# A change to a kernel

A Trainium2 kernel in raw Bass. Each change is traced through the code before it is run; then its result is given, and at the end why.

## The inputs

From the reference program:

~~~python
kernel_name = 'mk_decoder_preln_d1_seqx_r8_495d3c'
~~~

The reference program's inputs, by name, type and shape:

~~~text
x: float32 [4, 256, 256]
ctx_512: float32 [4, 256, 64]
L0_attn_Wqkv: float32 [768, 256]
L0_attn_Wout: float32 [256, 256]
L0_xattn_Wq: float32 [64, 64]
L0_xattn_Wk: float32 [64, 64]
L0_xattn_gamma_raw: float32 []
L0_ffn_gate_w: float32 [256, 64]
L0_ffn_bias: float32 [64]
L0_ffn_w_gate: float32 [64, 256, 96]
L0_ffn_w_up: float32 [64, 256, 96]
L0_ffn_w_down: float32 [64, 96, 256]
L0_ffn_ws_gate: float32 [256, 96]
L0_ffn_ws_up: float32 [256, 96]
L0_ffn_ws_down: float32 [96, 256]
~~~

## The kernel

This version passes the check below. Parts that the changes do not touch are left out, as marked.

~~~python
from contextlib import ExitStack
import numpy as np
import concourse.bass as bass
from concourse import mybir
F32 = mybir.dt.float32
BF16 = mybir.dt.bfloat16
I32 = mybir.dt.int32
ALU = mybir.AluOpType
ACT = mybir.ActivationFunctionType
AX = mybir.AxisListType.X
P = 128
B, S, E = 4, 256, 256
T = B * S
NT = T // P
TPB = S // P
H, D = 16, 16
DC = 64
HC = 4
TOPA = max(1, int(S * 0.3))
NE, KE, FF = 64, 6, 96
NG, KG = 8, 4
CAP = 2 * (2 * 128 * KE // NE)
CP = 64
SCALE = 2.5
NP = NE // 2
EPG = 8
PPG = EPG // 2
NSM = NE // EPG
ROUTED = NT - TPB
RA = 8
RP = 16
CPG = EPG * CAP // P
NC = NSM * CPG
NX = 12
NY = 8
LAG = 10
NZ = 4
PIECES = [(t, slice(0, E)) for t in range(NT - 1)] + [(NT - 1, slice(0, E // 2)), (NT - 1, slice(E // 2, E))]
HOTTED = {PPG * (g - 3): g for g in range(3, NSM)}
MAPPED = {0: 2, **{p + 2: g for p, g in HOTTED.items()}}
INDEXED = {1: 2, **{p + 3: g for p, g in HOTTED.items()}}
WARM = (5, 10, 0, 8)
EPS = 1e-5
NEG = -1e30
V_TOKEN8, V_FAR, V_RANK, V_TILE8, V_TOKEN, V_WEIGHT = range(6)
TERMS_Q = (0, 0, 0, 1, 1, 2)
TERMS_K = (0, 1, 2, 0, 1, 0)
KT = len(TERMS_Q) * D
HPC = P // D
STEPS = [(step[:-1] if step[0] not in "FG" else step[0], int(step[-1] if step[0] not in "FG" else step[1:])) for step in """
# ... lines 51 to 58 left out
S_UNITS = [("S", 0, 0), ("S", 0, 1), ("S", 1, 0), ("S", 1, 1), ("S", 1, 2), ("S", 1, 3)]
T_UNITS = [("T", 1, 0), ("T", 0, 0), ("T", 0, 1), ("T", 1, 1), ("T", 0, 2), ("T", 0, 3)]
AREAS = {"gen": [], "proj": [], "unit": [], "out": []}
USES = {"A1b": ("gen", "xnT"), "A1d": ("gen", "v"), "D1a": ("gen", "aT"), "D1d": ("gen", "onT"), "D1e": ("gen", "att"),
        "D3a": ("gen", "x3T"), "D3b": ("gen", "lg"), "X0": ("proj", "QT"), "X1": ("proj", "KT"), "A1c": ("proj", "qk"), "D1b": ("proj", "otok"),
        "P": ("out", "pos")}
NORMS = []
# ... lines 66 to 76 left out
        AREAS["unit"] += [(T_UNITS[_n], _b - 1)] * (_b >= 1) + [(S_UNITS[_n], _b)] * (_b < B)
    if _st in ("Sa", "Sc"):
        AREAS["unit"] += [("sg" if _st == "Sa" else "sd", _b)]
AREAS["unit"] += [(_n, _i) for _n, _i in (("sg", 0), ("sd", 0), ("sg", 1)) if (_n, _i) not in AREAS["unit"]]
AREAS["out"] += [("pos", 1)]
AREAS["proj"] += [("sd", 1)]
def nth(area, name):
    return AREAS[area].index(name)
def decoder_kernel(nc, x, cosT, sinT, ctxT, wxT, wqkvT, woT, gamma, gate_w, bias, w_gu, w_dn, ws_gu, ws_dn, out):
    qk_dram = nc.dram_tensor("qk_parts", [B, 2, 3, P, TPB * S], BF16, kind="Internal").ap()
    x3_dram = nc.dram_tensor("moe_input", [T, E], F32, kind="Internal").ap()
    z_dram = nc.dram_tensor("expert_rows", [T * 8, E], F32, kind="Internal").ap()
    with ExitStack() as ctx:
        def sb(name, shape, dt=F32):
            return ctx.enter_context(nc.sbuf_tensor(name, shape, dt))
        def pb(name, shape):
            return ctx.enter_context(nc.psum_tensor(name, shape, F32))
        def sem(name):
            return ctx.enter_context(nc.semaphore(name))
# ... lines 96 to 100 left out
        ring_dn = sb("ring_dn", [P, RA, 2, E])
# ... lines 102 to 111 left out
        keep = sb("keep", [P, NT, NE])
# ... lines 113 to 119 left out
        ARENA = 32000
        arena = sb("arena", [P, ARENA])
        at = {"attention": 0, "moe": 0}
        def cut(phase, *shape, dt=F32):
            n = int(np.prod(shape))
            words = n if dt != BF16 else (n + 1) // 2
            a = arena[:, at[phase]:at[phase] + words]
            at[phase] += words
            if dt != F32:
                a = a.bitcast(dt)
            names = "abcde"[:len(shape)]
            if len(shape) > 1:
                a = a.rearrange(f"p ({' '.join(names)}) -> p {' '.join(names)}",
                                **{k: v for k, v in zip(names[1:], shape[1:])})
            return a
        AT = "attention"
        wqkv = cut(AT, 2, 3 * E)
        cosb = cut(AT, S)
        sinb = cut(AT, S)
        xn = cut(AT, 2, TPB, E)
        xnT = cut(AT, 2, 2, S)
        qkc = cut(AT, 4, S)
        qks = cut(AT, 4, S)
        parts = cut(AT, 3, 4, S, dt=BF16)
        qst1, kst1 = cut(AT, H, S, dt=BF16), cut(AT, H, S, dt=BF16)
        simS = cut(AT, NT, S)
        work = cut(AT, 2, S)
        wo = cut(AT, 2, E)
        masks = cut(AT, P, dt=BF16)
        sel = cut(AT, H, P, dt=BF16)
        late = ring[:, RA - 6:].rearrange("p r e c g f -> p (r e c g f)")[:, 0:H * S].bitcast(BF16).rearrange("p (a h s) -> p a h s", a=2, h=H)
        qst = [cut(AT, H, S, dt=BF16), qst1, late[:, 0]]
        kst = [cut(AT, H, S, dt=BF16), kst1, late[:, 1]]
# ... lines 153 to 168 left out
        MO = "moe"
# ... lines 170 to 208 left out
        at[MO] = base
        zin = cut(MO, NZ, KE, E)
        fin = cut(MO, NZ, E)
        unit = pb("unit", [P, 2, 1024])
        proj = pb("proj", [P, 1024])
        gen = pb("gen", [P, 512])
        outp = pb("outp", [P, 512])
        genb = gen[:, :].bitcast(BF16)
        x_in = [sem(f"x_in{b}") for b in range(B)]
        ctx_in, gamma_in, rope_in, wqkv_in, wo_in, moe_in = (sem(n) for n in ("ctx_in", "gamma_in", "rope_in", "wqkv_in", "wo_in", "moe_in"))
        parts_out = [[sem(f"parts_out{b}_{j}") for j in range(3)] for b in range(B)]
        stack_in = [sem(f"stack_in{b}") for b in range(B)]
        x3_out = sem("x3_out")
        z_zeroed = sem("z_zeroed")
        ring_in = [sem(f"ring_in{i}") for i in range(RP)]
        gathered = [sem(f"gathered{i}") for i in range(NX)]
        scattered = [sem(f"scattered{i}") for i in range(NY)]
        z_in = [sem(f"z_in{i}") for i in range(NZ)]
        out_done = [sem(f"out_done{i}") for i in range(NZ)]
        dve_step, act_step, pool_step = sem("dve_step"), sem("act_step"), sem("pool_step")
# ... lines 229 to 231 left out
        ident_ready, pads_ready, const_ready, order_ready, pick_ready, vals_init = (
            sem(n) for n in ("ident_ready", "pads_ready", "const_ready", "order_ready", "pick_ready", "vals_init"))
        zero_ready = sem("zero_ready")
        gamma_sig = sem("gamma_sig")
        var_ready, rstd_ready = sem("var_ready"), sem("rstd_ready")
        xn_ready, shuffled, sin_done, roped, part0, rest_ready, part1, part2 = (
            sem(n) for n in ("xn_ready", "shuffled", "sin_done", "roped", "part0", "rest_ready", "part1", "part2"))
# ... lines 239 to 249 left out
        def filled(eng, area, name):
            eng.wait_ge(full[area], nth(area, name) + 1)
        def emptied(eng, area, name):
            n = nth(area, name)
            if area == "unit":
                eng.wait_ge(free["unit"][n % 2], n // 2 + 1)
            else:
                eng.wait_ge(free[area], n + 1)
        def unit_free(name):
            return free["unit"][nth("unit", name) % 2]
        def unit_at(name):
            return unit[:, nth("unit", name) % 2, :]
        def gate_up_weights(p):
            s = p % RP
            return ring[:, s].rearrange("p e c g f -> p e c (g f)") if s < RA else ring2[:, s - RA]
        def down_weights(p):
            s = p % RP
            return ring_dn[:, s] if s < RA else ring2_dn[:, s - RA]
        def probs_at(key):
            return prob[:, T_UNITS.index(key), :]
        block = ctx.enter_context(nc.Block())
        @block.sync
        def _(sp):
# ... lines 273 to 281 left out
                sp.dma_start(res[:, TPB * b:TPB * b + TPB, :], xv[:, TPB * b:TPB * b + TPB, :]).then_inc(x_in[b], 16)
            sp.dma_start(wo, woT.rearrange("(c p) n -> p c n", p=P)).then_inc(wo_in, 16)
            sp.dma_start(gatew[:, :, :], gate_w.rearrange("(c p) n -> p c n", p=P)).then_inc(moe_in, 16)
            sp.dma_start(wsgu[:, :, :], ws_gu.rearrange("(c p) n -> p c n", p=P)).then_inc(moe_in, 16)
            sp.dma_start(wsdn[:, :], ws_dn).then_inc(moe_in, 16)
            sp.dma_start(biasb[:, :], bias.to_broadcast((P, NE))).then_inc(moe_in, 16)
            def ring_fill(p):
                sp.dma_start(gate_up_weights(p).rearrange("p e c n -> p (e c n)"), w_gu[p]).then_inc(ring_in[p % RP], 16)
                sp.dma_start(down_weights(p)[0:FF].rearrange("p e n -> p (e n)"), w_dn[p]).then_inc(ring_in[p % RP], 16)
            def store(b, j):
                sp.wait_ge((part0, part1, part2)[j], b + 1)
                sp.dma_start(qk_dram[b, :, j].rearrange("a p n -> p a n"), parts[:, j].rearrange("p (a c) s -> p a (c s)", a=2)).then_inc(parts_out[b][j], 16)
            def load(b, newest):
                sp.wait_ge(parts_out[b][newest], 16)
                for a, dst, terms in ((0, qst, TERMS_Q), (1, kst, TERMS_K)):
                    for n, m in ((0, 3), (3, 2), (5, 1)):
                        if max(terms[n:n + m]) != newest:
                            continue
                        to = dst[b % 3][n * D:(n + m) * D].rearrange("p h s -> p (h s)")
                        src = qk_dram[b, a].rearrange("j (d h) n -> (j d) (h n)", d=D)
                        if m > 1 and terms[n] == terms[n + 1]:
                            src = src[terms[n] * D:(terms[n] + 1) * D].unsqueeze(0).broadcast_to((m, D, H * S))
                        else:
                            src = src[terms[n] * D:(terms[n] + m) * D]
                        sp.dma_start(to, src).then_inc(stack_in[b], 16)
            later = {("A2d", 1): range(0, 1), ("A2d", 2): range(1, RA - 6), ("D3a", 1): range(RA - 6, RA), ("D3a", 3): range(RA, RP)}
            for stage, b in STEPS:
                if stage == "A2d":
                    if b >= 3:
                        filled(sp, "unit", (T_UNITS[-1], b - 3))
                    store(b, 0)
                    store(b, 1)
                    load(b, 0)
                    store(b, 2)
                    load(b, 1)
                    load(b, 2)
                    if b == 1:
                        sp.wait_ge(zero_ready, 1)
                        zv = z_dram.rearrange("(t p k) n -> t p k n", p=P, k=8)
                        for t in range(NT):
                            sp.dma_start(zv[t, :, 0:KE, :], zero[:, :].unsqueeze(1).broadcast_to((P, KE, E))).then_inc(z_zeroed, 16)
                if stage == "D3a":
                    sp.wait_ge(x3_ready, b + 1)
                    sp.dma_start(x3_dram.rearrange("(t p) e -> p t e", p=P)[:, TPB * b:TPB * b + TPB, :],
                                 x3[:, TPB * b:TPB * b + TPB, :]).then_inc(x3_out, 16)
                if (stage, b) == ("D3a", 1):
# ... lines 328 to 339 left out
            def rows_in(i):
                t, cols = PIECES[i]
                sp.dma_start(zin[:, i % NZ, :, cols], zv[t, :, 0:KE, cols]).then_inc(z_in[i % NZ], 16)
# ... lines 343 to 349 left out
            for s in range(NZ):
                sp.wait_ge(out_done[s], 16 * len(range(s, len(PIECES), NZ)))
        @block.tensor
        def _(pe):
            mm = nc.tensor.matmul
            def claim(area, name):
                n = nth(area, name)
                if area == "unit":
                    if n >= 2:
                        pe.wait_ge(free["unit"][n % 2], n // 2)
                elif n >= 1:
                    pe.wait_ge(free[area], n)
            def context_projection(m):
                claim("proj", ("QT", 0) if m == 0 else ("KT", 0))
                if m == 0:
                    pe.wait_ge(pads_ready, 1)
                    pe.wait_ge(ctx_in, 32)
                for n in range(2):
                    last = mm(proj[:, n * 512:(n + 1) * 512], wx[:, m, :], ctxs[:, n * 512:(n + 1) * 512], start=True, stop=True)
                last.then_inc(full["proj"], 1)
            def similarity():
                emptied(pe, "proj", ("KT", 0))
                for u in range(2):
                    for j in range(4):
                        t = 4 * u + j
                        b = t // TPB
                        last = mm(unit[:, u, j * S:(j + 1) * S], cq[:, t * P:(t + 1) * P], ck[:, b * S:(b + 1) * S], start=True, stop=True)
                    last.then_inc(full["unit"], 1)
            def transpose_norm(b):
                claim("gen", ("xnT", b))
                pe.wait_ge(ident_ready, 1)
                pe.wait_ge(xn_ready, b + 1)
                for c in range(2):
                    for t in range(TPB):
                        last = nc.tensor.transpose(gen[:, (2 * c + t) * P:(2 * c + t + 1) * P], xn[:, b % 2, t, c * P:(c + 1) * P], identf[:, :])
                last.then_inc(full["gen"], 1)
            def project_qk(b):
                emptied(pe, "gen", ("xnT", b))
                pe.wait_ge(wqkv_in, 16)
                claim("proj", ("qk", b))
                for m in range(4):
                    for c in range(2):
                        last = mm(proj[:, m * S:(m + 1) * S], wqkv[:, c, m * P:(m + 1) * P], xnT[:, b % 2, c, :], start=(c == 0), stop=(c == 1))
                last.then_inc(full["proj"], 1)
            def project_v(b):
                claim("gen", ("v", b))
                for t in range(TPB):
                    for c in range(2):
                        last = mm(gen[:, t * E:(t + 1) * E], xnT[:, b % 2, c, t * P:(t + 1) * P], wqkv[:, c, 2 * E:3 * E], start=(c == 0), stop=(c == 1))
                last.then_inc(full["gen"], 1)
            def s_unit(b, key):
                _, t, u = key
                claim("unit", (key, b))
                n = P * (t + 1)
                for j in range(1024 // n):
                    h = 1024 // n * u + j
                    area = unit_at((key, b))[:, j * n:(j + 1) * n]
                    mm(area, qst[b % 3][0:KT, h, t * P:(t + 1) * P], kst[b % 3][0:KT, h, 0:n], start=True, stop=False)
                    last = mm(area[:, n - P:n], identb[:, :], masks, start=False, stop=True)
                last.then_inc(full["unit"], 1)
            def t_unit(b, key):
                _, kt, u = key
                claim("unit", (key, b))
                w = S - kt * P
                for j in range(1024 // w):
                    h = 1024 // w * u + j
                    area = unit_at((key, b))[:, j * w:(j + 1) * w]
                    mm(area, kst[b % 3][0:KT, h, kt * P:(kt + 1) * P], qst[b % 3][0:KT, h, kt * P:S], start=True, stop=False)
                    last = mm(area, sel[:, h, :], nmT[:, kt * P:S], start=False, stop=True)
                last.then_inc(full["unit"], 1)
            def pv(b, hg):
                key0, key1 = ("T", 0, hg), ("T", 1, hg // 2)
                order = T_UNITS
                pe.wait_ge(prob_ready, 6 * b + max(order.index(key0), order.index(key1)) + 1)
                if hg % 2 == 0:
                    claim("out", (hg // 2, b))
# ... lines 426 to 435 left out
            def shifts_turned(b):
                if b >= 1:
                    claim("gen", ("mT", b - 1))
                    pe.wait_ge(shift_ready, b)
                    for t in range(TPB):
                        last = nc.tensor.transpose(genb[:, t * P:(t + 1) * P], nmp[:, t, :], identb[:, :])
                    last.then_inc(full["gen"], 1)
                else:
                    pe.wait_ge(const_ready, 1)
            def units(n):
                def step(b):
                    if n == 0 and b >= 1:
                        emptied(pe, "gen", ("mT", b - 1))
                    if n == 0 and b < B:
                        pe.wait_ge(stack_in[b], 16 * 6)
                    if b >= 1:
                        t_unit(b - 1, T_UNITS[n])
                    if b < B:
                        s_unit(b, S_UNITS[n])
                    if b >= 1 and n >= 3:
                        pv(b - 1, n - 3)
                return step
            def last_outputs(b):
                if b >= 1:
                    pv(b - 1, 3)
            def adjacency_turned(b):
                claim("gen", ("aT", b))
                pe.wait_ge(adj_row, b + 1)
                for i in range(TPB):
                    for j in range(TPB):
                        last = nc.tensor.transpose(gen[:, i * S + j * P:i * S + (j + 1) * P], adj[:, TPB * b + j, i * P:(i + 1) * P], identf[:, :])
                last.then_inc(full["gen"], 1)
            def heads_by_token(b):
                claim("proj", ("otok", b))
                emptied(pe, "out", (1, b))
                for t in range(TPB):
                    for hg in range(4):
                        last = nc.tensor.transpose(proj[:, (4 * t + hg) * P:(4 * t + hg + 1) * P], oT[:, hg, t * P:(t + 1) * P], identf[:, :])
                last.then_inc(full["proj"], 1)
            def heads_by_dim(b):
                claim("gen", ("onT", b))
                emptied(pe, "proj", ("otok", b))
                for c in range(2):
                    for t in range(TPB):
                        last = nc.tensor.transpose(gen[:, (2 * c + t) * P:(2 * c + t + 1) * P], otok[:, t, c * P:(c + 1) * P], identf[:, :])
                last.then_inc(full["gen"], 1)
            def project_out(b):
                claim("gen", ("att", b))
                emptied(pe, "gen", ("onT", b))
                pe.wait_ge(wo_in, 16)
                for t in range(TPB):
                    for c in range(2):
                        last = mm(gen[:, t * E:(t + 1) * E], onT[:, c, t * P:(t + 1) * P], wo[:, c, :], start=(c == 0), stop=(c == 1))
                last.then_inc(full["gen"], 1)
            def transpose_x3(b):
                claim("gen", ("x3T", b))
                pe.wait_ge(x3_ready, b + 1)
                for c in range(2):
                    for t in range(TPB):
                        last = nc.tensor.transpose(gen[:, (2 * c + t) * P:(2 * c + t + 1) * P], x3[:, TPB * b + t, c * P:(c + 1) * P], identf[:, :])
                last.then_inc(full["gen"], 1)
            def router(b):
                claim("gen", ("lg", b))
                emptied(pe, "gen", ("x3T", b))
                pe.wait_ge(moe_in, 64)
                for t in range(TPB):
                    for c in range(2):
                        g = TPB * b + t
                        last = mm(gen[:, t * NE:(t + 1) * NE], x3T[:, c, g * P:(g + 1) * P], gatew[:, c, :], start=(c == 0), stop=(c == 1))
                last.then_inc(full["gen"], 1)
            def shared_in(n):
                claim("unit", ("sg", n))
                emptied(pe, "gen", ("x3T", 2 * n + 1))
                for g in range(2):
                    for c in range(2):
                        last = mm(unit_at(("sg", n))[0:FF, g * 512:(g + 1) * 512], wsgu[:, c, g * FF:(g + 1) * FF], x3T[:, c, n * 512:(n + 1) * 512], start=(c == 0), stop=(c == 1))
                last.then_inc(full["unit"], 1)
            def shared_out(n):
                area, to = (("unit", unit_at(("sd", 0))), ("proj", proj))[n]
                claim(area, ("sd", n))
                emptied(pe, "unit", ("sg", n))
                for j in range(4):
                    t = 4 * n + j
                    last = mm(to[:, j * E:(j + 1) * E], hsh[0:FF, t * P:(t + 1) * P], wsdn[:, :], start=True, stop=True)
                last.then_inc(full[area], 1)
            def positions(n):
                claim("out", ("pos", n))
                pe.wait_ge(sel_ready, n + 1)
                pe.wait_ge(order_ready, 1)
                pe.wait_ge(pick_ready, 1)
                sf = selb.rearrange("p t e -> p (t e)")
                t0, t1 = ((0, ROUTED), (ROUTED, NT))[n]
                for j in range(t1):
                    last = mm(outp[:, t0 * NE:t1 * NE], ones[:, :] if j else tri[:, :], sf[:, (NT - 1 - j + t0) * NE:(NT - 1 - j + t1) * NE], start=(j == 0), stop=(j == t1 - 1))
                last.then_inc(full["out"], 1)
            def keep_clock(n):
                for _ in range(n):
                    mm(proj[:, 0:448], ones[:, :], selb.rearrange("p t e -> p (t e)")[:, 0:448], start=True, stop=True)
# ... lines 534 to 555 left out
            def tokens_in(k):
                pe.wait_ge(gathered[k % NX], 16 * (k // NX + 1))
                if k >= 2:
                    pe.wait_ge(xt_free, k - 1)
                for c in range(2):
                    last = nc.tensor.transpose(unit[:, 0, (k % 2) * 512 + c * P:(k % 2) * 512 + (c + 1) * P], xg[:, k % NX, c * P:(c + 1) * P], identf[:, :])
                last.then_inc(xt_full, 1)
# ... lines 563 to 576 left out
            def hidden(p):
                pe.wait_ge(hid_ready, p + 1)
                if p >= 1:
                    pe.wait_ge(ht_free, p)
                nc.tensor.transpose(outp[0:FF, 0:P], hid[:, p % 2, :], identf[:, :]).then_inc(ht_full, 1)
            def down(p):
                pe.wait_ge(ht_free, p + 1)
                if p >= 2:
                    pe.wait_ge(y_free, p - 1)
                for e in range(2):
                    last = mm(proj[CP * e:CP * e + CP, (p % 2) * 512:(p % 2) * 512 + E], hidT[:, p % 2, CP * e:CP * (e + 1)],
                              down_weights(p)[:, e, :], start=True, stop=True, tile_position=(0, CP * e))
                last.then_inc(y_full, 1)
# ... lines 590 to 623 left out
        def _(sc):
            steps = [0]
            act_fn = nc.scalar.activation
            def link(ins):
                steps[0] += 1
                ins.then_inc(act_step, 1)
                sc.wait_ge(act_step, steps[0])
            def copy_ctx(name, dst):
                filled(sc, "proj", (name, 0))
                nc.scalar.copy(dst, proj[:, :]).then_inc(free["proj"], 1)
            def similarity():
                sc.wait_ge(gamma_in, 16)
                act_fn(gam[:, 1:2], gam[:, 0:1], ACT.Sigmoid).then_inc(gamma_sig, 1)
                for u in range(2):
                    filled(sc, "unit", ("sim", u))
                    nc.scalar.copy(simS[:, 4 * u:4 * u + 4, :].rearrange("p t s -> p (t s)"), unit[:, u, :]).then_inc(sim_ready, 1)
                    act_fn(adj[:, 4 * u:4 * u + 4, :].rearrange("p t s -> p (t s)"), unit[:, u, :], ACT.Sigmoid,
                           scale=1.0 / (HC * (DC // HC) ** 0.5)).then_inc(free["unit"][u], 1)
            def norm_dims(b):
                filled(sc, "gen", ("xnT", b))
                nc.scalar.copy(xnT[:, b % 2].rearrange("p c s -> p (c s)"), gen[:, :]).then_inc(free["gen"], 1)
            def values(b):
                filled(sc, "gen", ("v", b))
                if b == 0:
                    sc.wait_ge(pads_ready, 2)
                if b >= 3:
                    filled(sc, "out", (1, b - 3))
                nc.scalar.copy(vaug[:, b % 3, :, :, 0:D], gen[:, :].rearrange("p (t h d) -> p t h d", t=TPB, h=H)).then_inc(free["gen"], 1)
            def first_part(b):
                sc.wait_ge(roped, b + 1)
                if b >= 1:
                    for j in range(3):
                        sc.wait_ge(parts_out[b - 1][j], 16)
                nc.scalar.copy(parts[:, 0], qkc).then_inc(part0, 1)
            def second_part(b):
                sc.wait_ge(rest_ready, b + 1)
                nc.scalar.copy(parts[:, 1], qkc).then_inc(part1, 1)
            def head_outputs(b, half):
                filled(sc, "out", (half, b))
                if b >= 1:
                    filled(sc, "proj", ("otok", b - 1))
                nc.scalar.copy(oT[:, 2 * half:2 * half + 2, :].rearrange("p g s -> p (g s)"), outp[:, :]).then_inc(free["out"], 1)
            def exponentials(n):
                def step(m):
                    if m == 0:
                        return
# ... lines 670 to 680 left out
            def last_outputs(m):
                if m >= 1:
                    head_outputs(m - 1, 1)
            def output_dims(b):
                filled(sc, "gen", ("onT", b))
                nc.scalar.copy(onT.rearrange("p c s -> p (c s)"), gen[:, :]).then_inc(free["gen"], 1)
            def x3_dims(b):
                filled(sc, "gen", ("x3T", b))
                nc.scalar.copy(x3T[:, :, b * S:(b + 1) * S], gen[:, :].rearrange("p (c s) -> p c s", c=2)).then_inc(free["gen"], 1)
            def logits(b):
                filled(sc, "gen", ("lg", b))
                nc.scalar.copy(logit[:, TPB * b:TPB * b + TPB, :], gen[:, 0:TPB * NE].rearrange("p (t e) -> p t e", t=TPB)).then_inc(free["gen"], 1)
            def scores(n):
                tiles = slice(*((0, ROUTED), (ROUTED, NT))[n])
                if n == 0:
                    filled(sc, "gen", ("v", B - 1))
                emptied(sc, "gen", ("lg", (ROUTED // TPB - 1, B - 1)[n]))
                act_fn(score[:, tiles, :], logit[:, tiles, :], ACT.Sigmoid).then_inc(score_ready, 1)
            def shared_silu(n):
                filled(sc, "unit", ("sg", n))
                act_fn(ssh[0:FF, n * 512:(n + 1) * 512], unit_at(("sg", n))[0:FF, 0:512], ACT.Silu).then_inc(sh_act, 1)
            def slot_infos(g):
                if g >= 2:
                    sc.wait_ge(index_ready, g - 1)
                    sc.wait_ge(token_ready, g - 1)
                sc.wait_ge(chunk_full if g == 0 else info_full, g + 1)
                nc.scalar.copy(infoc[:, g % 2].rearrange("p j v -> p (j v)"), gen[:, PPG * 8:PPG * 8 + CPG * 2]).then_inc(chunk_free, 1)
                if g == 0:
                    sc.wait_ge(info_full, 1)
# ... lines 710 to 724 left out
            for p in range(NP + 3):
                if 0 <= p - 1 < NP:
                    q = p - 1
                    sc.wait_ge(gu_full, q + 1)
                    if q >= 2:
                        sc.wait_ge(hid_ready, q - 1)
                    act_fn(act[:, q % 2, :], unit[:, 1, (q % 2) * 512:(q % 2) * 512 + FF], ACT.Silu).then_inc(act_ready, 1)
                if 0 <= p - 3 < NP:
                    q = p - 3
# ... lines 734 to 741 left out
        def _(gp):
            steps = [0]
            def link(ins):
                steps[0] += 1
                ins.then_inc(pool_step, 1)
                gp.wait_ge(pool_step, steps[0])
            pool = nc.gpsimd
            link(pool.memset(cexp[:, 0:1], -0.5))
            link(pool.memset(identf[:, :], 0.0))
            pool.affine_select(out=identf[:, :], in_=identf[:, :], compare_op=ALU.not_equal, fill=1.0,
                               base=0, pattern=[[-1, P]], channel_multiplier=1).then_inc(ident_ready, 1)
            gp.wait_ge(ident_ready, 1)
            def inverse_root(kind, b):
                gp.wait_ge(var_ready, NORMS.index((kind, b)) + 1)
                if NORMS.index((kind, b)):
                    gp.wait_ge(rstd_ready, NORMS.index((kind, b)))
                k = int(kind[2]) - 1
                link(pool.tensor_scalar(srs[:, :], mv[:, k, :, 1], EPS, None, ALU.add))
                end = pool.tensor_tensor(rstd[:, k, :], srs[:, :], cexp[:, 0:1].broadcast_to((P, TPB)), ALU.pow)
                if kind == "ln2":
                    link(end)
                    end = pool.tensor_scalar(rstd[:, k, :], rstd[:, k, :], gam[:, 2:3], None, ALU.mult)
                end.then_inc(rstd_ready, 1)
# ... lines 765 to 777 left out
            def gamma_constants():
                gp.wait_ge(gamma_sig, 1)
                link(pool.tensor_scalar(gam[:, 2:3], gam[:, 1:2], -1.0, 1.0, ALU.mult, ALU.add))
                link(pool.tensor_scalar(gam[:, 3:4], gam[:, 1:2], 0.5, None, ALU.mult))
                for u in range(2):
                    emptied(gp, "unit", ("sim", u))
                    half = adj[:, 4 * u:4 * u + 4, :].rearrange("p t s -> p (t s)")
                    pool.tensor_scalar(half, half, gam[:, 3:4], None, ALU.mult).then_inc(adj_half, 1)
                pool.memset(zero[:, :], 0.0).then_inc(zero_ready, 1)
            def moe_constants():
                link(pool.memset(tri[:, :], 1.0))
                link(pool.affine_select(out=tri[:, :], in_=tri[:, :], compare_op=ALU.is_ge, fill=0.0, base=-1,
                                        pattern=[[1, P]], channel_multiplier=-1))
                link(pool.memset(ones[:, :], 1.0))
                link(pool.iota(iotac[:, :, :], pattern=[[1, CAP], [0, NT]], base=-CP, channel_multiplier=0, allow_small_or_imprecise_dtypes=True))
                link(pool.memset(keep[:, :, :], 1.0))
                link(pool.memset(keep[:, :, 0:1], 0.0))
                pool.memset(ring_dn[FF:P].rearrange("p a e n -> p (a e n)"), 0.0).then_inc(order_ready, 1)
                gp.wait_ge(order_ready, 1)
            def times_sin(b):
                if b == 0:
                    return
                gp.wait_ge(shuffled, b)
                pool.tensor_tensor(qks, qks, sinb.unsqueeze(1).broadcast_to((P, 4, S)), ALU.mult).then_inc(sin_done, 1)
            def rope_sum(b):
                if b >= 1:
                    gp.wait_ge(sin_done, b + 1)
                    emptied(gp, "proj", ("qk", b))
                    pool.tensor_tensor(qkc, qkc, qks, ALU.add).then_inc(roped, 1)
            def first_rest(b):
                if b >= 1:
                    gp.wait_ge(part0, b + 1)
                    pool.tensor_tensor(qkc, qkc, parts[:, 0], ALU.subtract).then_inc(rest_ready, 1)
            def third_part(b):
                if b >= 1:
                    gp.wait_ge(part1, b + 1)
                    pool.tensor_tensor(parts[:, 2], qkc, parts[:, 1], ALU.subtract).then_inc(part2, 1)
                if b == 1:
                    gamma_constants()
                if b == 2:
                    moe_constants()
            def norm1(b):
                inverse_root("ln1", b)
                if b == 0:
                    constants()
            def causal(n):
                def step(m):
                    if m == 0:
                        return
                    key = T_UNITS[n]
                    emptied(gp, "unit", (key, m - 1))
                    w = S - key[1] * P
                    v = prob[:, n, :].rearrange("p (h q) -> p h q", q=w)[:, :, 0:P]
                    pool.affine_select(out=v, in_=v, compare_op=ALU.is_ge, fill=0.0, base=0,
                                       pattern=[[0, 1024 // w], [1, P]], channel_multiplier=-1).then_inc(prob_ready, 1)
                return step
            def routing_constants(_):
                filled(gp, "gen", ("v", B - 1))
                for j in range(3):
                    gp.wait_ge(parts_out[B - 1][j], 16)
                filled(gp, "unit", (T_UNITS[-1], 1))
                link(pool.memset(gsum, NEG))
                link(pool.memset(gpick, NEG))
                link(pool.memset(epick, 3 * NEG))
                link(pool.memset(cand[:, :, NE:], 3 * NEG))
                pool.memset(selb[:, 0:NT - 1, :], 0.0).then_inc(pick_ready, 1)
                gp.wait_ge(pick_ready, 1)
                link(pool.memset(vals.rearrange("p t e v -> p (t e v)"), -16.0 * T))
                for col, step, first in ((V_TOKEN8, 8, 0), (V_TOKEN, 1, 0), (V_TILE8, 0, 8 * P)):
                    end = pool.iota(vals[:, :, :, col], pattern=[[first, NT], [0, NE]], base=0,
                                    channel_multiplier=step, allow_small_or_imprecise_dtypes=True)
                    if col != V_TILE8:
                        link(end)
                end.then_inc(vals_init, 1)
            run = {"V": routing_constants, "A1a": norm1, "A2a": times_sin, "A2b": rope_sum, "A2c": first_rest, "A2d": third_part,
                   "D1e": lambda b: inverse_root("ln2", b), "D2": lambda b: inverse_root("ln3", b), **{f"U{n}": causal(n) for n in range(6)}}
            for stage, b in STEPS:
                if stage in run:
                    run[stage](b)
            gp.wait_ge(x3_ready, B)
            emptied(gp, "gen", ("onT", B - 1))
            filled(gp, "gen", ("att", B - 1))
# ... lines 860 to 863 left out
            def gather(k):
                gp.wait_ge(token_ready, k // CPG + 1)
                if k >= NX:
                    gp.wait_ge(xt_full, k - NX + 1)
                pool.indirect_dma_start(out=xg[:, k % NX, :], out_offset=None, in_=x3_dram,
                                        in_offset=bass.IndirectOffsetOnAxis(ap=toki[:, k:k + 1], axis=0)).then_inc(gathered[k % NX], 16)
            def scatter(p):
                gp.wait_ge(y_free, p + 1)
                pool.indirect_dma_start(out=z_dram, out_offset=bass.IndirectOffsetOnAxis(ap=rowi[:, p:p + 1], axis=0),
                                        in_=yrow[:, p % NY, :], in_offset=None, bounds_check=T * 8 - 1,
                                        oob_is_err=False).then_inc(scattered[p % NY], 16)
            gp.wait_ge(x3_out, 16 * B)
            gp.wait_ge(z_zeroed, 16 * NT)
            for p in range(NP + LAG):
                if p < NP and p % PPG < CPG:
# ... lines 879 to 882 left out
        def _(ve):
            steps = [0]
            v = nc.vector
            def mark(ins):
                steps[0] += 1
                ins.then_inc(dve_step, 1)
                return steps[0]
            def need(n):
                ve.wait_ge(dve_step, n)
            def link(ins):
                need(mark(ins))
# ... lines 894 to 924 left out
            def fill(n):
                for _ in range(n):
                    at_tile[0] = max(at_tile[0], next(filler))
            def stats(kind, b, src):
                k = int(kind[2]) - 1
                if NORMS.index((kind, b)):
                    ve.wait_ge(var_ready, NORMS.index((kind, b)))
                ends = [mark(v.bn_stats(st6[:, t, :], src[:, t, :])) for t in range(TPB)]
                for t in range(TPB):
                    need(ends[t])
                    ins = v.bn_aggr(mv[:, k, t, :], st6[:, t, :])
                ins.then_inc(var_ready, 1)
            def normalise(dst, src, kind, b):
                k = int(kind[2]) - 1
                ve.wait_ge(rstd_ready, NORMS.index((kind, b)) + 1)
                for t in range(TPB):
                    ins = v.tensor_scalar(dst[:, t, :], src[:, t, :], mv[:, k, t, 0:1], rstd[:, k, t:t + 1], ALU.subtract, ALU.mult)
                return ins
            def pads():
                v.memset(ctxs[DC:P, :], 0.0)
                v.memset(wx[DC:P, :, :], 0.0)
                v.memset(wx[0:DC, :, DC:P], 0.0).then_inc(pads_ready, 1)
            def value_pads():
                link(v.memset(vaug.rearrange("p a t h d -> p (a t h d)"), 0.0))
                v.memset(vaug[:, :, :, :, D:D + 1].rearrange("p a t h o -> p (a t h) o"), 1.0).then_inc(pads_ready, 1)
            def rows_of(b):
                return res[:, TPB * b:TPB * b + TPB, :]
            def adj_of(b):
                return adj[:, TPB * b:TPB * b + TPB, :]
            def norm1_stats(b):
                ve.wait_ge(x_in[b], 16)
                if b >= 1:
                    ve.wait_ge(xn_ready, b)
                stats("ln1", b, rows_of(b))
            def norm1(b):
                if b >= 2:
                    filled(ve, "gen", ("xnT", b - 2))
                normalise(xn[:, b % 2], rows_of(b), "ln1", b).then_inc(xn_ready, 1)
                if b == 0:
                    value_pads()
            def rope_products(b):
                filled(ve, "proj", ("qk", b))
                ve.wait_ge(rope_in, 32)
                if b >= 1:
                    ve.wait_ge(part2, b)
                pv = proj[:, :].rearrange("p (m s) -> p m s", m=4)
                ins = v.stream_shuffle(qks.rearrange("p m s -> p (m s)"), proj[:, :], [i ^ HPC for i in range(32)])
                if b == 0:
                    done = mark(ins)
                else:
                    ins.then_inc(shuffled, 1)
                v.tensor_tensor(qkc, pv, cosb.unsqueeze(1).broadcast_to((P, 4, S)), ALU.mult).then_inc(free["proj"], 1)
                if b == 0:
                    need(done)
                    v.tensor_tensor(qks, qks, sinb.unsqueeze(1).broadcast_to((P, 4, S)), ALU.mult).then_inc(sin_done, 1)
            def rope_sum(b):
                if b >= 1:
                    return
                ve.wait_ge(sin_done, b + 1)
                emptied(ve, "proj", ("qk", b))
                v.tensor_tensor(qkc, qkc, qks, ALU.add).then_inc(roped, 1)
            def first_rest(b):
                if b == 0:
                    ve.wait_ge(part0, 1)
                    v.tensor_tensor(qkc, qkc, parts[:, 0], ALU.subtract).then_inc(rest_ready, 1)
            def third_part(b):
                if b == 0:
                    ve.wait_ge(part1, 1)
                    v.tensor_tensor(parts[:, 2], qkc, parts[:, 1], ALU.subtract).then_inc(part2, 1)
            def shifts_turned(b):
                if b >= 1:
                    filled(ve, "gen", ("mT", b - 1))
                    if b >= 2:
                        filled(ve, "unit", (T_UNITS[-1], b - 2))
                    v.tensor_copy(nmT, genb[:, 0:S]).then_inc(free["gen"], 1)
            def maxima(i):
                def step(b):
                    if b == B:
                        return
                    key = S_UNITS[i]
                    _, t, u = key
                    n = P * (t + 1)
                    c = 1024 // n
                    filled(ve, "unit", (key, b))
                    v.tensor_reduce(nmax[:, t, c * u:c * u + c], unit_at((key, b)).rearrange("p (h k) -> p h k", k=n), axis=AX,
                                    op=ALU.max, negate=True).then_inc(unit_free((key, b)), 1)
                return step
            def shift_parts(b):
                if b == B:
                    return
                emptied(ve, "unit", (S_UNITS[-1], b))
                emptied(ve, "unit", (S_UNITS[-2], b))
                if b >= 1:
                    filled(ve, "gen", ("mT", b - 1))
                link(v.tensor_copy(nmp[:, :, 0:H], nmax))
                link(v.tensor_tensor(nmr, nmax, nmp[:, :, 0:H], ALU.subtract))
                link(v.tensor_copy(nmp[:, :, H:2 * H], nmr))
                v.tensor_tensor(nmp[:, :, 2 * H:3 * H], nmr, nmp[:, :, H:2 * H], ALU.subtract).then_inc(shift_ready, 1)
            def add_transposed(b):
                filled(ve, "gen", ("aT", b))
                v.tensor_tensor(adj_of(b), adj_of(b), gen[:, :].rearrange("p (t e) -> p t e", t=TPB), ALU.add).then_inc(free["gen"], 1)
            def head_average(b):
                filled(ve, "proj", ("otok", b))
                ov = proj[:, :].rearrange("p (t h d) -> p t h d", t=TPB, d=32)
                link(v.reciprocal(rec, ov[:, :, :, D]))
                if b >= 1:
                    filled(ve, "gen", ("onT", b - 1))
                v.tensor_tensor(otok.rearrange("p t (h d) -> p t h d", d=D), ov[:, :, :, 0:D],
                                rec.unsqueeze(3).broadcast_to((P, TPB, H, D)), ALU.mult).then_inc(free["proj"], 1)
            def attention_residual(b):
                filled(ve, "gen", ("att", b))
                v.tensor_tensor(rows_of(b), rows_of(b), gen[:, :].rearrange("p (t e) -> p t e", t=TPB), ALU.add).then_inc(free["gen"], 1)
                emptied(ve, "gen", ("att", b))
                stats("ln2", b, rows_of(b))
            def mixing(b):
                link(normalise(mix, rows_of(b), "ln2", b))
                link(v.tensor_tensor(mix, mix, adj_of(b), ALU.add))
                link(v.tensor_tensor(rows_of(b), rows_of(b), mix, ALU.add))
                stats("ln3", b, rows_of(b))
            def moe_input(b):
                normalise(x3[:, TPB * b:TPB * b + TPB, :], rows_of(b), "ln3", b).then_inc(x3_ready, 1)
            def routing(n):
                t0, t1 = ((0, ROUTED), (ROUTED, NT))[n]
                nt = t1 - t0
                ts = slice(t0, t1)
                gs = slice(t0 * NG, t1 * NG)
                if n == 0:
                    for j in range(3):
                        ve.wait_ge(parts_out[B - 1][j], 16)
                    filled(ve, "gen", ("v", B - 1))
                    ve.wait_ge(pick_ready, 1)
                ve.wait_ge(score_ready, n + 1)
                done = mark(v.tensor_tensor(sbias[:, ts], score[:, ts], biasb[:, :].unsqueeze(1).broadcast_to((P, nt, NE)), ALU.add))
                yield
                g8 = sbias[:, ts].rearrange("p t (g j) -> p (t g) j", j=NE // NG)
                need(done)
                hi = mark(v.tensor_tensor(hi1[:, gs], g8[:, :, 0:4], g8[:, :, 4:8], ALU.max))
                yield
# ... lines 1063 to 1158 left out
            def route_some(n):
                for _ in range(n):
                    next(routed, None)
            def shared_hidden(n):
                ve.wait_ge(sh_act, n + 1)
                cols = slice(n * 512, (n + 1) * 512)
                v.tensor_tensor(hsh[0:FF, cols], ssh[0:FF, cols], unit_at(("sg", n))[0:FF, 512:1024], ALU.mult).then_inc(unit_free(("sg", n)), 1)
            def shared_add(n):
                area, of = (("unit", unit_at(("sd", 0))), ("proj", proj[:, :]))[n]
                filled(ve, area, ("sd", n))
                r = res[:, 4 * n:4 * n + 4, :].rearrange("p t e -> p (t e)")
                v.tensor_tensor(r, r, of, ALU.add).then_inc(free["proj"] if n else unit_free(("sd", 0)), 1)
            def one_hot(g, half):
                if g >= 2:
                    ve.wait_ge(info_full, g - 1)
                n = EPG // 2
                e0 = EPG * g + n * half
                v.tensor_tensor(hotbuf[:, g % 2, n * half:n * (half + 1)], slot[:, e0:e0 + n, :].unsqueeze(2).broadcast_to((P, n, CAP, NT)),
                                iotac[:, :, :].unsqueeze(1).broadcast_to((P, n, CAP, NT)), ALU.is_equal).then_inc(hot_ready, 1)
            def chunk_tokens(g):
                ve.wait_ge(chunk_free, g + 1)
                o = g % 2
                v.scalar_tensor_tensor(toki[:, CPG * g:CPG * (g + 1)], infoc[:, o, :, 0], 0.125, infoc[:, o, :, 1], ALU.mult, ALU.add).then_inc(token_ready, 1)
            def indices(g):
                ve.wait_ge(info_free, g + 1)
                o = g % 2
                cols = slice(PPG * g, PPG * (g + 1))
                if g >= 2:
                    ve.wait_ge(index_ready, g)
                done = mark(v.reduce_sum(rowf[:, o], info[:, o, :, V_TOKEN8:V_TILE8 + 1], axis=AX))
                v.reduce_sum(wslot[:, cols], info[:, o, :, V_WEIGHT:V_WEIGHT + 3], axis=AX)
                need(done)
                v.tensor_scalar(rowi[:, cols], rowf[:, o], 16.0 * T - 1.0, None, ALU.add).then_inc(index_ready, 1)
# ... lines 1192 to 1260 left out
def rope_tables():
    inv = 1.0 / np.float32(10000.0) ** (np.arange(0, D, 2, dtype=np.float32) / np.float32(D))
    ang = np.outer(np.arange(S, dtype=np.float32), inv.astype(np.float32)).astype(np.float32)
    ang = np.concatenate([ang, ang], axis=-1).T
    sign = np.where(np.arange(D) % 2 == 0, -1.0, 1.0).astype(np.float32)[:, None]
    cos, sin = np.cos(ang).astype(np.float32), (np.sin(ang) * sign).astype(np.float32)
    return np.repeat(cos, HPC, axis=0), np.repeat(sin, HPC, axis=0)
def kernel(x, ctx_512, L0_attn_Wqkv, L0_attn_Wout, L0_xattn_Wq, L0_xattn_Wk, L0_xattn_gamma_raw, L0_ffn_gate_w, L0_ffn_bias,
# ... lines 1269 to 1294 left out
    for name, arr in ins.items():
        arr = _np.ascontiguousarray(arr)
        arrays[f"in_{name}"] = arr
        args.append(nc.dram_tensor(f"in_{name}", arr.shape, _mybir.dt.from_np(arr.dtype), kind="ExternalInput").ap())
    args.append(nc.dram_tensor("out_0", (T, E), _mybir.dt.float32, kind="ExternalOutput").ap())
# ... lines 1300 to 1303 left out
~~~

## The check

Each version is built for the chip and then run in the instruction-level simulator with its race detector on. The run must end, and the outputs must be finite and agree with the reference within bounds. A version can fail by a data race, a semaphore race, a deadlock, NaN or inf, wrong values, a read of memory that it has not written, or a refusal by the build. The simulator fills memory that was never written with NaN and refuses most reads of bytes that still belong to an earlier tile.

## Change 1, to the kernel above

~~~diff
--- before.py
+++ after.py
@@ -83,7 +83,6 @@
 def nth(area, name):
     return AREAS[area].index(name)
 def decoder_kernel(nc, x, cosT, sinT, ctxT, wxT, wqkvT, woT, gamma, gate_w, bias, w_gu, w_dn, ws_gu, ws_dn, out):
-    qk_dram = nc.dram_tensor("qk_parts", [B, 2, 3, P, TPB * S], BF16, kind="Internal").ap()
     x3_dram = nc.dram_tensor("moe_input", [T, E], F32, kind="Internal").ap()
     z_dram = nc.dram_tensor("expert_rows", [T * 8, E], F32, kind="Internal").ap()
     with ExitStack() as ctx:
@@ -140,7 +139,8 @@
         xnT = cut(AT, 2, 2, S)
         qkc = cut(AT, 4, S)
         qks = cut(AT, 4, S)
-        parts = cut(AT, 3, 4, S, dt=BF16)
+        parts = [cut(AT, 3, 4, S, dt=BF16),
+                 ring_dn[:, RA - 6:].rearrange("p r e n -> p (r e n)")[:, 0:6 * S].bitcast(BF16).rearrange("p (j a s) -> p j a s", j=3, a=4)]
         qst1, kst1 = cut(AT, H, S, dt=BF16), cut(AT, H, S, dt=BF16)
         simS = cut(AT, NT, S)
         work = cut(AT, 2, S)
@@ -216,7 +216,6 @@
         genb = gen[:, :].bitcast(BF16)
         x_in = [sem(f"x_in{b}") for b in range(B)]
         ctx_in, gamma_in, rope_in, wqkv_in, wo_in, moe_in = (sem(n) for n in ("ctx_in", "gamma_in", "rope_in", "wqkv_in", "wo_in", "moe_in"))
-        parts_out = [[sem(f"parts_out{b}_{j}") for j in range(3)] for b in range(B)]
         stack_in = [sem(f"stack_in{b}") for b in range(B)]
         x3_out = sem("x3_out")
         z_zeroed = sem("z_zeroed")
@@ -288,34 +287,22 @@
             def ring_fill(p):
                 sp.dma_start(gate_up_weights(p).rearrange("p e c n -> p (e c n)"), w_gu[p]).then_inc(ring_in[p % RP], 16)
                 sp.dma_start(down_weights(p)[0:FF].rearrange("p e n -> p (e n)"), w_dn[p]).then_inc(ring_in[p % RP], 16)
-            def store(b, j):
+            def stack(b, j):
                 sp.wait_ge((part0, part1, part2)[j], b + 1)
-                sp.dma_start(qk_dram[b, :, j].rearrange("a p n -> p a n"), parts[:, j].rearrange("p (a c) s -> p a (c s)", a=2)).then_inc(parts_out[b][j], 16)
-            def load(b, newest):
-                sp.wait_ge(parts_out[b][newest], 16)
                 for a, dst, terms in ((0, qst, TERMS_Q), (1, kst, TERMS_K)):
-                    for n, m in ((0, 3), (3, 2), (5, 1)):
-                        if max(terms[n:n + m]) != newest:
-                            continue
-                        to = dst[b % 3][n * D:(n + m) * D].rearrange("p h s -> p (h s)")
-                        src = qk_dram[b, a].rearrange("j (d h) n -> (j d) (h n)", d=D)
-                        if m > 1 and terms[n] == terms[n + 1]:
-                            src = src[terms[n] * D:(terms[n] + 1) * D].unsqueeze(0).broadcast_to((m, D, H * S))
-                        else:
-                            src = src[terms[n] * D:(terms[n] + m) * D]
-                        sp.dma_start(to, src).then_inc(stack_in[b], 16)
+                    src = parts[b % 2][:, j, 2 * a:2 * a + 2, :].rearrange("p c s -> p (c s)")
+                    for n, term in enumerate(terms):
+                        if term == j:
+                            to = dst[b % 3][n * D:(n + 1) * D].rearrange("p (g c) s -> p g (c s)", c=2)
+                            sp.dma_start(to, src).then_inc(stack_in[b], 16)
             later = {("A2d", 1): range(0, 1), ("A2d", 2): range(1, RA - 6), ("D3a", 1): range(RA - 6, RA), ("D3a", 3): range(RA, RP)}
             for stage, b in STEPS:
                 if stage == "A2d":
                     if b >= 3:
                         filled(sp, "unit", (T_UNITS[-1], b - 3))
-                    store(b, 0)
-                    store(b, 1)
-                    load(b, 0)
-                    store(b, 2)
-                    load(b, 1)
-                    load(b, 2)
-                    if b == 1:
+                    for j in range(3):
+                        stack(b, j)
+                    if b == B - 1:
                         sp.wait_ge(zero_ready, 1)
                         zv = z_dram.rearrange("(t p k) n -> t p k n", p=P, k=8)
                         for t in range(NT):
@@ -447,7 +434,7 @@
                     if n == 0 and b >= 1:
                         emptied(pe, "gen", ("mT", b - 1))
                     if n == 0 and b < B:
-                        pe.wait_ge(stack_in[b], 16 * 6)
+                        pe.wait_ge(stack_in[b], 16 * 2 * len(TERMS_Q))
                     if b >= 1:
                         t_unit(b - 1, T_UNITS[n])
                     if b < B:
@@ -651,13 +638,12 @@
                 nc.scalar.copy(vaug[:, b % 3, :, :, 0:D], gen[:, :].rearrange("p (t h d) -> p t h d", t=TPB, h=H)).then_inc(free["gen"], 1)
             def first_part(b):
                 sc.wait_ge(roped, b + 1)
-                if b >= 1:
-                    for j in range(3):
-                        sc.wait_ge(parts_out[b - 1][j], 16)
-                nc.scalar.copy(parts[:, 0], qkc).then_inc(part0, 1)
+                if b >= 2:
+                    sc.wait_ge(stack_in[b - 2], 16 * 2 * len(TERMS_Q))
+                nc.scalar.copy(parts[b % 2][:, 0], qkc).then_inc(part0, 1)
             def second_part(b):
                 sc.wait_ge(rest_ready, b + 1)
-                nc.scalar.copy(parts[:, 1], qkc).then_inc(part1, 1)
+                nc.scalar.copy(parts[b % 2][:, 1], qkc).then_inc(part1, 1)
             def head_outputs(b, half):
                 filled(sc, "out", (half, b))
                 if b >= 1:
@@ -791,8 +777,7 @@
                 link(pool.memset(ones[:, :], 1.0))
                 link(pool.iota(iotac[:, :, :], pattern=[[1, CAP], [0, NT]], base=-CP, channel_multiplier=0, allow_small_or_imprecise_dtypes=True))
                 link(pool.memset(keep[:, :, :], 1.0))
-                link(pool.memset(keep[:, :, 0:1], 0.0))
-                pool.memset(ring_dn[FF:P].rearrange("p a e n -> p (a e n)"), 0.0).then_inc(order_ready, 1)
+                pool.memset(keep[:, :, 0:1], 0.0).then_inc(order_ready, 1)
                 gp.wait_ge(order_ready, 1)
             def times_sin(b):
                 if b == 0:
@@ -807,11 +792,11 @@
             def first_rest(b):
                 if b >= 1:
                     gp.wait_ge(part0, b + 1)
-                    pool.tensor_tensor(qkc, qkc, parts[:, 0], ALU.subtract).then_inc(rest_ready, 1)
+                    pool.tensor_tensor(qkc, qkc, parts[b % 2][:, 0], ALU.subtract).then_inc(rest_ready, 1)
             def third_part(b):
                 if b >= 1:
                     gp.wait_ge(part1, b + 1)
-                    pool.tensor_tensor(parts[:, 2], qkc, parts[:, 1], ALU.subtract).then_inc(part2, 1)
+                    pool.tensor_tensor(parts[b % 2][:, 2], qkc, parts[b % 2][:, 1], ALU.subtract).then_inc(part2, 1)
                 if b == 1:
                     gamma_constants()
                 if b == 2:
@@ -833,10 +818,10 @@
                 return step
             def routing_constants(_):
                 filled(gp, "gen", ("v", B - 1))
-                for j in range(3):
-                    gp.wait_ge(parts_out[B - 1][j], 16)
+                gp.wait_ge(stack_in[B - 1], 16 * 2 * len(TERMS_Q))
                 filled(gp, "unit", (T_UNITS[-1], 1))
                 link(pool.memset(gsum, NEG))
+                link(pool.memset(ring_dn[FF:P].rearrange("p a e n -> p (a e n)"), 0.0))
                 link(pool.memset(gpick, NEG))
                 link(pool.memset(epick, 3 * NEG))
                 link(pool.memset(cand[:, :, NE:], 3 * NEG))
@@ -986,11 +971,11 @@
             def first_rest(b):
                 if b == 0:
                     ve.wait_ge(part0, 1)
-                    v.tensor_tensor(qkc, qkc, parts[:, 0], ALU.subtract).then_inc(rest_ready, 1)
+                    v.tensor_tensor(qkc, qkc, parts[b % 2][:, 0], ALU.subtract).then_inc(rest_ready, 1)
             def third_part(b):
                 if b == 0:
                     ve.wait_ge(part1, 1)
-                    v.tensor_tensor(parts[:, 2], qkc, parts[:, 1], ALU.subtract).then_inc(part2, 1)
+                    v.tensor_tensor(parts[b % 2][:, 2], qkc, parts[b % 2][:, 1], ALU.subtract).then_inc(part2, 1)
             def shifts_turned(b):
                 if b >= 1:
                     filled(ve, "gen", ("mT", b - 1))
@@ -1049,8 +1034,7 @@
                 ts = slice(t0, t1)
                 gs = slice(t0 * NG, t1 * NG)
                 if n == 0:
-                    for j in range(3):
-                        ve.wait_ge(parts_out[B - 1][j], 16)
+                    ve.wait_ge(stack_in[B - 1], 16 * 2 * len(TERMS_Q))
                     filled(ve, "gen", ("v", B - 1))
                     ve.wait_ge(pick_ready, 1)
                 ve.wait_ge(score_ready, n + 1)
~~~

### Trace

1. Hunks in order.
- `qk_dram` goes.
- `parts` becomes a list: an arena cut, and a view of `ring_dn[:, RA - 6:]`.
- `parts_out` goes.
- `store`/`load` become `stack`, SBUF to SBUF, onto `stack_in[b]`.
- The z zeroing moves from b == 1 to b == B - 1.
- The PE wait becomes `16 * 2 * len(TERMS_Q)`.
- `first_part` waits `stack_in[b - 2]`; `second_part` indexes `parts[b % 2]`.
- The `ring_dn` pad memset moves from `moe_constants` to `routing_constants`; `order_ready` moves to the `keep` memset.
- Pool and Vector `first_rest`/`third_part` index `parts[b % 2]`.
- `routing_constants` and `routing` wait `stack_in[B - 1]`.

2. Shape of the new buffer. `ring_dn` is [128, 8, 2, 256], so one slot is 512 words. `RA - 6` is 2, and `0:6 * S` is 1536 words, exactly slots 2, 3 and 4. As BF16 that is 3072 = 3 × 4 × 256 elements, matching `(j a s)`. The arena cut keeps its size, so the later attention cuts do not move. The view uses the same slice, rearrange and bitcast form as `late`, and `ring_dn` is allocated earlier.

3. Does `stack` place the same data? Old path: DRAM row p of 512 elements was read as `(d h)` with d = 16, h = 8, so p = 8d + g, and destination partition d received g-major runs of 512. New path: the source is [128, 512] in p order; the destination is [16, 8, 512] from `"p (g c) s -> p g (c s)"`. Flat order sends p = 8d + g to partition d, run g. These are identical. Row blocks: Q terms 0,0,0,1,1,2 and K terms 0,1,2,0,1,0 each take part `term`. The old pieces (0,3), (3,2), (5,1) gave the same rows.

4. Are the two shapes legal together? The old broadcast DMA already paired [48, 4096] with [3, 16, 4096], so the builder accepts unequal shapes of equal count. The Trainium skill, on DMA, warns that an SBUF pattern whose later dim steps partitions mis-addresses. Here the source steps partitions in dim 0 only (128), the destination in dim 0 only (16), and its later dims stay inside a row. The engine count is the largest divisor of 128 and 16 up to 16, namely 16. Nothing is cast: both sides are BF16.

5. Semaphore counts. For each b, j = 0 issues 3 + 3 DMAs, j = 1 issues 2 + 2, j = 2 issues 1 + 1: 12, or 192 increments. `16 * 2 * len(TERMS_Q)` is 192. Every printed wait on `stack_in[b]` asks for this total, so no partial mixture of DMAs can meet it. The skill's warning about sharing a semaphore concerns waits below the total.

6. Reuse of `parts[b % 2]`. At b = 0 and 1 each buffer is new. At b = 2 `first_part` waits `stack_in[0]` at 192; at b = 3, `stack_in[1]`. Could a Pool read of part 0 from b - 2 still be open? The chain is `rest_ready` → `part1` → `part2` → the j = 2 DMAs → `stack_in[b - 2]`, so it has ended. `second_part` and `third_part` follow through `rest_ready` and `part1`. `qkc` stays guarded by `part2` in `rope_products`, where `ve.wait_ge(part2, b)` is printed.

7. Writes into the stacks. For b = 3 the destination is `dst[0]`; SP still has `filled(sp, "unit", (T_UNITS[-1], b - 3))` before `stack`. PE reads after the full `stack_in[b]`. Closed by these two lines.

8. Who else writes `ring_dn` slots 2 to 4? `later` gives slot 0 at ("A2d", 1), slot 1 at ("A2d", 2), and slots 2 to 7 at ("D3a", 1). Can the last overtake the b = 3 read of `parts[1]`? The body of `if (stage, b) == ("D3a", 1):` is left out. The same fills overwrite `late` in `ring`, which holds batch 2's stacks until its last T unit. PE waits `stack_in[3]` at `n == 0`, b = 3, before `t_unit(2, T_UNITS[0])`. Any wait covering `late` therefore also follows all reads of `parts[1]`. The exact wait is hidden, but the passing fill needs one.

9. The pad memset. At its old place (third_part, b = 2) it would have met `parts[1]` before batch 3; it now sits after `gp.wait_ge(stack_in[B - 1], ...)`. It writes partitions 96 to 127, while `ring_fill` writes `[0:FF]`, 0 to 95, so the two are disjoint. `down` reads all 128 rows. Is it ordered? The memset is linked before the `pick_ready` increment, and PE waits `pick_ready` in `positions`. `order_ready` still follows linked memsets of `tri`, `ones` and the first `keep`, plus the second `keep`.

10. Arena reuse by `gsum`, `cand` and the rest. `parts[0]` is last read by the b = 2 stack DMAs; does the wait on `stack_in[3]` cover them? Pool also has `filled(gp, "unit", (T_UNITS[-1], 1))`, whose PE unit comes after PE waited for `stack_in[2]`. Vector's `routing` waits `pick_ready`, which follows that. Both are ordered.

11. Deadlock. SP at A2d waits `part0..2` and, at b = 3, the batch 0 unit, which the old stores also awaited. `stack_in[1]` at `first_part(3)` is an older event than the old `parts_out[2]`. The `zero_ready` wait at b = 3 needs Pool's `gamma_constants`, run at its third_part(1), before its part2 of b = 3. No cycle appears.

12. The moved zeroing. `zv` is assigned in the step loop before `rows_in` uses it. `zero` is written by `gamma_constants`; its allocation is left out, so later reuse of its bytes cannot be read off, although `zero[:, :]` looks like a plain tensor. Scatters still wait `z_zeroed` at 16 * NT.

13. Removed names. No printed line still uses `parts_out` or `qk_dram`; the hidden parts cannot be checked.

14. Forecast: no fault stands. The riskiest access is `parts[1]` inside `ring_dn`. It is closed for the memset by the `stack_in[B - 1]` wait and for the fills by the order in step 8. What remains is the hidden D3a wait, hidden uses of the altered names, and the SBUF-to-SBUF shape pairing. A pass is expected.

Verdict before the run: it passes the check (chance of passing: 82 in 100).

### Result

The version passed the check. It also gave the right result on a Trainium2 chip.

## Why change 1 passed

A near version failed with a data race:

~~~text
RaceCondition: Serialization hazard (Pool instruction with Q7 core 6 writing SBUF partitions 96-111 then Pool instruction with Q7 core 0 writing SBUF partitions 96-111): the earlier instruction is Pool instruction #86 and engine Pool is only synchronized with Pool instructions through #85 when the current instruction issues; two Q7 cores both reading, or both writing, the same 16 SBUF partitions at the same time can corrupt data and hang the Pool engine (seen on trn2 hardware). Make the Pool engine wait for the earlier instruction's completion before it issues the current one.
Earlier instruction:
[cut]
~~~

From that version to this one:

~~~diff
--- before.py
+++ after.py
@@ -821,6 +821,6 @@
                 gp.wait_ge(stack_in[B - 1], 16 * 2 * len(TERMS_Q))
                 filled(gp, "unit", (T_UNITS[-1], 1))
+                link(pool.memset(gsum, NEG))
                 link(pool.memset(ring_dn[FF:P].rearrange("p a e n -> p (a e n)"), 0.0))
-                link(pool.memset(gsum, NEG))
                 link(pool.memset(gpick, NEG))
                 link(pool.memset(epick, 3 * NEG))
~~~

The weak place is the new memset of `ring_dn[FF:P]` in `routing_constants`. It starts at partition 96, so core 0 serves 96-111. An instruction starting at partition 0 serves them with core 6. The rule comes from the message, and the GPSIMD page agrees that consecutive Pool instructions are no barrier between cores: Pool must wait for the earlier completion.

Here `link(pool.memset(gsum, NEG))` stands in front. `gsum` likely starts at partition 0 (its cut is left out), so each core takes it after its own share of the previous instruction. The `pool_step` wait in `link` then holds the padding until all cores are done. The padding is linked too, which protects `gpick`.

The near version put the padding first. The instruction before it is likely the last `tensor_tensor` of `inverse_root`, which only increments `rstd_ready`; the order in `STEPS` is left out, and the message does not name the pair. The preceding waits on `gen`, `stack_in[B - 1]` and `unit` do not establish its completion. So Pool was synchronized through #85 only, and core 0 could meet #86's core 6.

In the kernel before the change, the linked `keep` memset stood in front of the padding. The data path also holds: 12 DMAs give 192, the value every changed `stack_in` wait asks for.

The trace in hindsight. The forecast was right. Steps 3, 5 and 6 decided the data path: p = 8d + g on both sides, 12 × 16 = 192, and reuse of `parts[b % 2]` behind `stack_in[b - 2]`. Step 9 tested the moved memset for disjoint rows and for `pick_ready`, but never for the change of Q7 core at start partition 96, so the link on `gsum` went unnoticed. Step 8 rested on the left-out wait at ("D3a", 1), and steps 12 and 13 left hidden uses open. The pass settles these doubts for the check: the build accepted the SBUF-to-SBUF shapes of step 4, and no race came from the ring fills or the moved zeroing. The correct chip run is separate evidence of right values.

To carry over. When a GpSimd instruction whose operand starts at a partition other than 0 is moved, check that its Pool predecessor on the same partitions is covered by a completion wait, because the cores are counted from the operand's start. Semaphores from other engines do not supply that wait unless they follow the predecessor's completion.
